# A change to a kernel

A Trainium2 kernel in raw Bass. Each change is traced through the code before it is run; then its result is given, and at the end why.

## The inputs

From the reference program:

~~~python
kernel_name = 'mk_perceiver_d1_seqx_r4_1ae3d5'
~~~

The reference program's inputs, by name, type and shape:

~~~text
x: float32 [2, 64, 256]
ctx_1024: float32 [2, 1024, 256]
L0_xattn_Wq: float32 [256, 1024]
L0_xattn_Wkv: float32 [256, 2048]
L0_xattn_null_key: float32 [64]
L0_xattn_null_value: float32 [64]
L0_xattn_Wout: float32 [1024, 256]
L0_xattn_bout: float32 [256]
L0_attn_Wq: float32 [256, 256]
L0_attn_Wk: float32 [256, 256]
L0_attn_Wv: float32 [256, 512]
L0_attn_Wg: float32 [256, 512]
L0_attn_Wgk1: float32 [256, 16]
L0_attn_Wgk2: float32 [16, 256]
L0_attn_bgk2: float32 [256]
L0_attn_Wo: float32 [512, 256]
L0_attn_g_norm_weight: float32 [128]
L0_ffn_wg: float32 [256, 8]
L0_ffn_fc1_w: float32 [8, 1024, 256]
L0_ffn_fc1_b: float32 [8, 1024]
L0_ffn_fc2_w: float32 [8, 1024, 256]
L0_ffn_fc2_b: float32 [8, 256]
L0_ffn_ln_gamma: float32 [256]
L0_ffn_ln_beta: float32 [256]
~~~

## The kernel

This version passes the check below. Parts that the changes do not touch are left out, as marked.

~~~python
from contextlib import ExitStack
import numpy as np
import concourse.bass as bass
from concourse import mybir
F32 = mybir.dt.float32
F32R = mybir.dt.float32r
BF16 = mybir.dt.bfloat16
U32 = mybir.dt.uint32
ALU = mybir.AluOpType
ACT = mybir.ActivationFunctionType
AX = mybir.AxisListType
P = 128
B, S, D = 2, 64, 256
NK = 1024
H, DH = 16, 64
INNER = H * DH
DC = D // P
CK = 256
NC = NK // CK
KT = CK // P
G = 2
HG = H // G
PG = HG // 2
NPAIR = H // 2
PK = PG // KT
LH, LDK, LDV, LR = 4, 64, 128, 16
LEVELS = [32, 16, 8, 4, 2, 1]
NL = len(LEVELS)
GATE_NORM = 16.0
E, FH = 8, 1024
FC = FH // P
N_TOK = B * S
CAP = 2 * int(1.25 * ((N_TOK + E - 1) // E))
SLOTS = 64
LN_EPS = 1e-5
GATE_EPS = 1.1920929e-07
assert B * S == P and CAP <= SLOTS
C_EYE, C_ONES, C_STRICT, C_IOTA8, C_FIRST, C_MASK, C_DECAY, C_SLOT = 0, 128, 256, 384, 392, 400, 784, 1552
C_WIDTH = C_SLOT + E * SLOTS
# ... lines 40 to 47 left out
    for n, half in enumerate(LEVELS):
        block, right = t // (2 * half), t // half % 2 == 1
        edge = block * 2 * half + half
        cols = t[right]
# ... lines 52 to 59 left out
def block_kernel(nc, a, out):
    with ExitStack() as whole:
        def sem(name):
            return whole.enter_context(nc.semaphore(name))
        def alloc(stack, name, shape, dt=F32):
            return stack.enter_context(nc.sbuf_tensor(name, shape, dt))
        ps = whole.enter_context(nc.psum_tensor("ps", [P, 8, 512], F32))
        def keep(name, shape, dt=F32):
            return alloc(whole, name, shape, dt)
        const = keep("const", [P, C_WIDTH])
# ... lines 70 to 99 left out
        attn_a = ExitStack()
        w_k_stage = alloc(attn_a, "w_k_stage", [P, G, DC, INNER // G])
        stage_t = alloc(attn_a, "stage_t", [P, 2, DC, CK])
        stage_n = alloc(attn_a, "stage_n", [P, 2, KT, D])
        w_k_h = alloc(attn_a, "w_k_h", [P, G, DC, INNER // G], F32R)
        w_k_l = alloc(attn_a, "w_k_l", [P, G, DC, INNER // G], F32R)
        ctxT_h = alloc(attn_a, "ctxT_h", [P, 2, DC, CK], F32R)
        ctxT_l = alloc(attn_a, "ctxT_l", [P, 2, DC, CK], F32R)
        keys = alloc(attn_a, "keys", [P, 2, PG, CK])
        ctx_h = alloc(attn_a, "ctx_h", [P, 2, KT, D], F32R)
        ctx_l = alloc(attn_a, "ctx_l", [P, 2, KT, D], F32R)
        NE = 4
        ex = alloc(attn_a, "ex", [P, NE, 512])
        ex_h = alloc(attn_a, "ex_h", [P, NE, 512], F32R)
        ex_l = alloc(attn_a, "ex_l", [P, NE, 512], F32R)
        q_blk = alloc(attn_a, "q_blk", [P, NPAIR, B, P])
        null_k = alloc(attn_a, "null_k", [P, P])
        null_kt = alloc(attn_a, "null_kt", [P, P])
        qT = alloc(attn_a, "qT", [P, NPAIR, P])
        alloc(attn_a, "rest_of_seven_experts", [P, 4864])
        attn_b = ExitStack()
        w_v = alloc(attn_b, "w_v", [P, DC, INNER])
        w_out = alloc(attn_b, "w_out", [P, FC, D])
        mixT = alloc(attn_b, "mixT", [P, DC, H, B, S])
        ex_sum = alloc(attn_b, "ex_sum", [P, H, B, S])
        w_q = mixT[:, 0].rearrange("p h b s -> p (h b s)").rearrange("p (c n) -> p c n", c=DC)
# ... lines 126 to 184 left out
        ld_ctxT = [sem(f"ld_ctxT{n}") for n in range(B * NC)]
# ... lines 186 to 194 left out
        var_ready = sem("var_ready")
        rstd_ready = sem("rstd_ready")
        xn_ready = sem("xn_ready")
        xnT_psum = sem("xnT_psum")
        xnT_ready = sem("xnT_ready")
        zero_ready = sem("zero_ready")
        q_blk_zero = sem("q_blk_zero")
        q_psum = sem("q_psum")
        q_tanh = sem("q_tanh")
        q_ready = sem("q_ready")
        nk_tanh = sem("nk_tanh")
        null_psum = sem("null_psum")
        null_ready = sem("null_ready")
        wk_high = sem("wk_high")
        wk_ready = sem("wk_ready")
        ctxT_high = sem("ctxT_high")
        ctxT_ready = sem("ctxT_ready")
        ctx_ready = sem("ctx_ready")
        k_psum = sem("k_psum")
        k_ready = sem("k_ready")
        s_psum = sem("s_psum")
        e_ready = sem("e_ready")
        el_ready = sem("el_ready")
        esum_ready = sem("esum_ready")
        mix_done = sem("mix_done")
        mixT_ready = sem("mixT_ready")
# ... lines 221 to 281 left out
        NU = len(units)
        STEPS = NU * KT
        AHEAD = KT + 1
        def mix_bank(half, g):
            return 2 * half + g
        K_BANK, S_BANK = 4, 6
        NULL_BANK = (3, 0)
        Y_BANK = (2, 5)
        def den_bank(g):
            return (4, 6)[g]
        def value_bank(g):
            return (5, 7)[g]
        def w_k_piece(w, i):
            return w[:, i // KT, :, (i % KT) * PK * P:(i % KT + 1) * PK * P]
        block = whole.enter_context(nc.Block())
        @block.sync
        def _(sp):
            def load_ctxT(n):
                if n >= 2:
                    sp.wait_ge(ctxT_ready, n - 1)
                cols = slice(n * CK, (n + 1) * CK)
                sp.dma_start(stage_t[:, n % 2], a["ctxT"][:, cols].rearrange("(c p) n -> p c n", p=P)).then_inc(ld_ctxT[n], 16)
            def load_ctx(n):
                if n >= 2:
                    sp.wait_ge(ctx_ready, n - 1)
                rows = slice(n * CK, (n + 1) * CK)
                sp.dma_start(stage_n[:, n % 2], a["ctx"][rows].rearrange("(t p) d -> p t d", p=P)).then_inc(ld_ctx[n], 16)
            def load_wk(i):
                sp.dma_start(w_k_piece(w_k_stage, i),
                             a["Wkv"][:, i * PK * P:(i + 1) * PK * P].rearrange("(c p) n -> p c n", p=P)).then_inc(ld_wk[i], 16)
            def chunked(name, p=P):
                return a[name].rearrange("(c p) n -> p c n", p=p)
            def in_each_row(name):
                return a[name].rearrange("(o d) -> o d", o=1).broadcast_to([P, a[name].shape[0]])
# ... lines 316 to 319 left out
            for half in range(2):
                cols = slice(half * 512, (half + 1) * 512)
                sp.dma_start(w_q[:, :, cols], chunked("Wq")[:, :, cols]).then_inc(ld_wq[half], 16)
            load_wk(1)
            sp.dma_start(null_k[:], a["null_k"]).then_inc(ld_null, 16)
# ... lines 325 to 330 left out
            sp.dma_start(const[:, C_STRICT:], a["const"][:, C_STRICT:]).then_inc(ld_const, 16)
            sp.dma_start(bout[:], in_each_row("bout")).then_inc(ld_small, 16)
            sp.dma_start(gamma[:], in_each_row("gamma")).then_inc(ld_small, 16)
            sp.dma_start(beta[:], in_each_row("beta")).then_inc(ld_small, 16)
            sp.dma_start(gnorm[:], in_each_row("gnorm")).then_inc(ld_small, 16)
            sp.dma_start(b1[:], a["b1"]).then_inc(ld_small, 16)
            for e in range(E):
                half = SLOTS * (e % 2)
                sp.dma_start(b2[half:half + SLOTS, e // 2, :],
                             a["b2"][e:e + 1, :].broadcast_to([SLOTS, D])).then_inc(ld_small, 16)
            sp.dma_start(w_v[:], a["Wkv"][:, INNER:2 * INNER].rearrange("(c p) n -> p c n", p=P)).then_inc(ld_wv, 16)
            sp.dma_start(w_out[:], chunked("Wout")).then_inc(ld_wv, 16)
            load_ctxT(2)
# ... lines 344 to 352 left out
            for n in range(3, B * NC):
                load_ctxT(n)
                load_ctx(n)
            for e in range(E):
                if e == 0:
                    sp.wait_ge(ctx_ready, B * NC)
                if e == 1:
                    sp.wait_ge(k_psum, STEPS)
                if e == 2:
                    sp.wait_ge(mix_done, STEPS)
                    sp.wait_ge(esum_ready, STEPS)
                if e == 7:
                    sp.wait_ge(wo_psum, 1)
# ... lines 366 to 369 left out
            sp.wait_ge(st_out, 16)
        @block.gpsimd
        def _(pool):
            nc.gpsimd.memset(warmer[:], 0.5).then_inc(warmer_ready, 1)
            nc.gpsimd.memset(minus_half[:], -0.5).then_inc(half_ready, 1)
            pool.wait_ge(half_ready, 1)
            for n in range(3):
                pool.wait_ge(var_ready, n + 1)
                nc.gpsimd.tensor_tensor(stat[:, n, 9:10], stat[:, n, 8:9], minus_half[:, 0:1], ALU.pow).then_inc(rstd_ready, 1)
                if n == 0:
                    nc.gpsimd.memset(ex_sum[:], 0.0).then_inc(zero_ready, 1)
                    pool.wait_ge(zero_ready, 1)
                    pool.wait_ge(null_ready, 2)
                    for r in range(2):
                        row = slice(64 * r, 64 * r + 1)
                        heads = ex_sum[row].rearrange("p (j r) b q -> p r j (b q)", r=2)[:, r]
                        nc.gpsimd.tensor_copy(heads, null_ex[row]).then_inc(null_sums, 1)
                    pool.wait_ge(null_sums, 2)
                    pool.wait_ge(ld_null_v, 16)
                    nc.gpsimd.tensor_scalar(null_ex[:], null_ex[:], null_v[:], None, ALU.mult).then_inc(null_values, 1)
                    pool.wait_ge(ld_const, 16)
                    nc.gpsimd.tensor_copy(strict_b[:], strict).then_inc(triangle_ready, 1)
                    nc.gpsimd.tensor_copy(ones_b[:], ones).then_inc(triangle_ready, 1)
                    pool.wait_ge(wo_psum, 1)
                    nc.gpsimd.memset(lowT[:], 1.0).then_inc(zero_ready, 1)
                    nc.gpsimd.memset(lqT[:], 0.0).then_inc(zero_ready, 1)
                if n == 1:
                    pool.wait_ge(qk_ready, 3)
                    for pair, first, last in ((1, 0, 4), (0, 4, NL), (1, 4, NL)):
                        pool.wait_ge(dec_ready, 2 if first == 0 else 3)
                        nc.gpsimd.tensor_tensor(kx[:, pair, first:last], decay[:, pair, first:last],
                                                lkT[:, pair].unsqueeze(1).broadcast_to([P, last - first, P]),
                                                ALU.mult).then_inc(kx_pool, 1)
                    pool.wait_ge(ms_ready, 1)
                    nc.gpsimd.tensor_tensor(lstat[:, 2], lstat[:, 1], minus_half[:], ALU.pow).then_inc(lr_ready, 1)
                if n == 2:
                    nc.gpsimd.memset(hT[:], 0.0).then_inc(zero_ready, 1)
            pool.wait_ge(var_ready, 4)
            nc.gpsimd.tensor_tensor(stat[:, 3, 9:10], stat[:, 3, 8:9], minus_half[:, 0:1], ALU.pow).then_inc(rstd_ready, 1)
        @block.scalar
        def _(act):
            seq = [0]
            def link(ins):
                seq[0] += 1
                ins.then_inc(act_seq, 1)
                act.wait_ge(act_seq, seq[0])
            def copy(dst, src, done):
                nc.scalar.activation(dst, src, ACT.Copy).then_inc(done, 1)
            def split_wk(i):
                act.wait_ge(ld_wk[i], 16)
                copy(w_k_piece(w_k_h, i), w_k_piece(w_k_stage, i), wk_high)
            def keys_tanh(kp):
                u, i = divmod(kp, KT)
                act.wait_ge(k_psum, kp + 1)
                if u >= 2:
                    act.wait_ge(s_psum, KT * (u - 1))
                src = ps[:, K_BANK + kp % 2].rearrange("p (j n) -> p j n", j=PK)
                nc.scalar.activation(keys[:, u % 2, PK * i:PK * (i + 1)], src, ACT.Tanh).then_inc(k_ready, 1)
            split_wk(0)
            act.wait_ge(ld_ctxT[0], 16)
            copy(ctxT_h[:, 0], stage_t[:, 0], ctxT_high)
            split_wk(1)
            act.wait_ge(ld_null, 16)
            nc.scalar.activation(null_kt[:], null_k[:], ACT.Tanh).then_inc(nk_tanh, 1)
            keys_tanh(0)
            for j in range(2):
                act.wait_ge(q_psum, j + 1)
                src = ps[:, 1 + j].rearrange("p (j t) -> p j t", t=P)
                nc.scalar.activation(qT[:, 4 * j:4 * j + 4], src, ACT.Tanh).then_inc(q_tanh, 1)
                split_wk(2 + j)
            keys_tanh(1)
            keys_tanh(2)
            for j in range(2):
                act.wait_ge(null_psum, j + 1)
                nc.scalar.activation(null_ex[:, 4 * j:4 * j + 4], ps[:, NULL_BANK[j]].rearrange("p (j t) -> p j t", t=P),
                                     ACT.Exp, scale=DH ** -0.5).then_inc(null_ready, 1)
            for s in range(STEPS):
                act.wait_ge(s_psum, s + 1)
                r = s % NE
                if s >= NE:
                    act.wait_ge(esum_ready, s - NE + 1)
                    act.wait_ge(mix_done, s - NE + 1)
                nc.scalar.activation(ex[:, r], ps[:, S_BANK + s % 2], ACT.Exp, scale=DH ** -0.5)
                nc.scalar.activation(ex_h[:, r], ps[:, S_BANK + s % 2], ACT.Exp, scale=DH ** -0.5).then_inc(e_ready, 1)
                if s + AHEAD < STEPS:
                    keys_tanh(s + AHEAD)
            act.preload_act_table_set("natural_log_exp_and_others")
            for g in range(G):
                act.wait_ge(mix_done, STEPS - (G - 1 - g) * KT)
                for half in range(DC):
                    copy(mixT[:, half, HG * g:HG * (g + 1), B - 1, :],
# ... lines 461 to 467 left out
            for pair in range(2):
                act.wait_ge(dec_psum, pair + 1)
                nc.scalar.activation(decay[:, pair, 0:4], ps[:, 6 + pair].rearrange("p (l t) -> p l t", t=P), ACT.Exp,
                                     scale=1.0 / GATE_NORM).then_inc(dec_ready, 1)
            act.wait_ge(dec_psum, 3)
            nc.scalar.activation(decay[:, :, 4:NL], ps[:, 2].rearrange("p (j l t) -> p j l t", j=2, t=P), ACT.Exp,
                                 scale=1.0 / GATE_NORM).then_inc(dec_ready, 1)
            act.preload_act_table_set("exp_and_others")
            act.wait_ge(v_psum, 1)
            copy(lv[:], ps[:, 4], v_ready)
            act.wait_ge(g_psum, 1)
            nc.scalar.activation(silu[:, 0], ps[:, 5], ACT.Tanh, scale=0.5).then_inc(gtanh_ready, 1)
            for h in range(LH):
                act.wait_ge(lo_psum, h // 2 + 1)
# ... lines 482 to 489 left out
            act.wait_ge(below_ready, 1)
            nc.scalar.activation(top_exp[:], below[:], ACT.Exp, accum_out=gate_sum[:, 0:1]).then_inc(top_exp_ready, 1)
            act.wait_ge(xd_psum, 1)
            copy(xd[:, :, 0:P], ps[:, 6, 0:DC * P].rearrange("p (c n) -> p c n", c=DC), xd_ready)
            for n in range(E // 2):
# ... lines 495 to 502 left out
                for half in range(2):
# ... lines 504 to 506 left out
                    nc.scalar.activation(ht[:, 4 * half:4 * half + 4], hu[:, 4 * half:4 * half + 4], ACT.Tanh,
                                         scale=0.5).then_inc(ht_ready, 1)
                if n == 0:
                    act.wait_ge(gatedT_psum, 1)
                    copy(gatedT[:], ps[:, 3].rearrange("p (n t) -> p n t", t=P), gatedT_ready)
        @block.vector
        def _(dve):
            V = nc.vector
            seq = [0]
            def link(ins):
                seq[0] += 1
                ins.then_inc(dve_seq, 1)
                dve.wait_ge(dve_seq, seq[0])
            def norm_stats(n, src):
                link(V.bn_stats(stat[:, n, 0:6], src))
                link(V.bn_aggr(stat[:, n, 6:8], stat[:, n, 0:6]))
                V.tensor_scalar(stat[:, n, 8:9], stat[:, n, 7:8], LN_EPS, None, ALU.add).then_inc(var_ready, 1)
            def normalise(n, dst, src):
                dve.wait_ge(rstd_ready, n + 1)
                return V.tensor_scalar(dst, src, stat[:, n, 6:7], stat[:, n, 9:10], ALU.subtract, ALU.mult)
            def low_part(dst, full, high):
                return V.tensor_tensor(dst, full, high.bitcast(F32), ALU.subtract)
            def split_wk(i):
                dve.wait_ge(wk_high, i + 1)
                low_part(w_k_piece(w_k_l, i), w_k_piece(w_k_stage, i), w_k_piece(w_k_h, i)).then_inc(wk_ready, 1)
            def split_ctxT(n):
                r = n % 2
                if n == 0:
                    dve.wait_ge(ctxT_high, 1)
                else:
                    dve.wait_ge(ld_ctxT[n], 16)
                    if n >= 2:
                        dve.wait_ge(k_psum, G * KT * (n - 1))
                    link(V.tensor_copy(ctxT_h[:, r], stage_t[:, r]))
                low_part(ctxT_l[:, r], stage_t[:, r], ctxT_h[:, r]).then_inc(ctxT_ready, 1)
            def split_ctx(n):
                r = n % 2
                dve.wait_ge(ld_ctx[n], 16)
                if n >= 2:
                    dve.wait_ge(mix_done, G * KT * (n - 1))
                link(V.tensor_copy(ctx_h[:, r], stage_n[:, r]))
                low_part(ctx_l[:, r], stage_n[:, r], ctx_h[:, r]).then_inc(ctx_ready, 1)
            def evacuate(u):
                b, c, g = units[u]
                dve.wait_ge(mix_done, KT * (u + 1))
                for half in range(DC):
                    V.tensor_copy(mixT[:, half, HG * g:HG * (g + 1), b, :],
                                  ps[:, mix_bank(half, g)].rearrange("p (h q) -> p h q", q=S)).then_inc(mixT_ready, 1)
            def add_to_sum(s):
                b, c, g = units[s // KT]
                total = ex_sum[:, HG * g:HG * (g + 1), b, :]
                if s == 0:
                    dve.wait_ge(null_sums, 2)
                else:
                    dve.wait_ge(esum_ready, s)
                V.tensor_tensor(total, total, ex[:, s % NE].rearrange("p (h q) -> p h q", q=S),
                                ALU.add).then_inc(esum_ready, 1)
            V.memset(q_blk[:], 0.0).then_inc(q_blk_zero, 1)
            dve.wait_ge(ld_x, 16)
            norm_stats(0, x0[:])
            normalise(0, xn[:], x0[:]).then_inc(xn_ready, 1)
            split_wk(0)
            split_ctxT(0)
            dve.wait_ge(xnT_psum, 1)
            V.tensor_copy(xnT[:], ps[:, 0, 0:DC * P].rearrange("p (c t) -> p c t", c=DC)).then_inc(xnT_ready, 1)
            split_wk(1)
            dve.wait_ge(q_blk_zero, 1)
            for j in range(2):
                for r in range(2):
                    rows, cols = slice(64 * r, 64 * r + 64), slice(S * r, S * r + S)
                    dve.wait_ge(q_tanh, j + 1)
                    V.tensor_copy(q_blk[rows, 4 * j:4 * j + 4, :, cols],
                                  qT[rows, 4 * j:4 * j + 4].rearrange("p j (b q) -> p j b q", b=B)).then_inc(q_ready, 1)
                split_wk(2 + j)
            split_ctx(0)
            split_ctxT(1)
            for s in range(STEPS):
                u, t = divmod(s, KT)
                b, c, g = units[u]
                r = s % NE
                dve.wait_ge(e_ready, s + 1)
                if s >= NE:
                    dve.wait_ge(mix_done, s - NE + 1)
                low_part(ex_l[:, r], ex[:, r], ex_h[:, r]).then_inc(el_ready, 1)
                if s == 1:
                    add_to_sum(0)
                if s >= 1:
                    add_to_sum(s)
                n = b * NC + c
                if t == 0 and g == G - 1 and n + 1 < B * NC:
                    split_ctx(n + 1)
                if t == KT - 1 and g == G - 1 and n + 2 < B * NC:
                    split_ctxT(n + 2)
                if t == 0 and u >= 2 and units[u - 2][1] == NC - 1:
                    evacuate(u - 2)
            dve.wait_ge(ld_small, 16 * (5 + E))
            V.tensor_tensor(x0[:], x0[:], bout[:], ALU.add).then_inc(x0_ready, 1)
            for g in range(G):
                dve.wait_ge(den_psum, g + 1)
                V.reciprocal(share[:, g], ps[:, den_bank(g)].rearrange("p (j t) -> p j t", t=P)).then_inc(share_ready, 1)
            dve.wait_ge(null_values, 1)
            for g in range(G):
# ... lines 609 to 612 left out
                dve.wait_ge(share_ready, g + 1)
                V.tensor_tensor(mine, mine, share[:, g], ALU.mult).then_inc(o_ready, 1)
            dve.wait_ge(wo_psum, 1)
            norm_stats(1, ps[:, 2, 0:D])
# ... lines 617 to 623 left out
            def scaled_queries(r):
                rows = slice(64 * r, 64 * r + 64)
                V.tensor_scalar(lqT[rows, :, r, :], qk[rows, 0], LDK ** -0.5, None, ALU.mult).then_inc(qk_ready, 1)
            scaled_queries(0)
            dve.wait_ge(gln_ready, 1)
            V.scalar_tensor_tensor(out=gate[:, 3], in0=ps[:, 3, D:2 * D], scalar=0.0, in1=gate[:, 2], op0=ALU.min,
                                   op1=ALU.subtract).then_inc(g_ready, 1)
            scaled_queries(1)
            V.tensor_copy(lkT[:], qk[:, 1]).then_inc(qk_ready, 1)
            dve.wait_ge(qk_ready, 3)
            def decayed_queries(pair, levels):
                for n in levels:
                    half = LEVELS[n]
                    right = lqT[:, pair].rearrange("p r (m w l) -> p r m w l", w=2, l=half)[:, :, :, 1, :]
                    dec = decay[:, pair, n].rearrange("p (m w l) -> p m w l", w=2, l=half)[:, :, 1, :]
                    dec = dec.unsqueeze(1).broadcast_to([P, 2, 64 // half, half])
                    V.tensor_tensor(qx[:, pair, n].rearrange("p r (m l) -> p r m l", l=half), right, dec,
                                    ALU.mult).then_inc(qx_ready, 1)
            dve.wait_ge(dec_ready, 1)
            V.tensor_tensor(kx[:, 0, 0:4], decay[:, 0, 0:4], lkT[:, 0].unsqueeze(1).broadcast_to([P, 4, P]),
                            ALU.mult).then_inc(kx_ready, 1)
            decayed_queries(0, range(4))
            dve.wait_ge(dec_ready, 2)
# ... lines 647 to 651 left out
            for pair in range(2):
                V.tensor_tensor(att[:, 2 * pair:2 * pair + 2], ps[:, 0, 256 * pair:256 * pair + 256].rearrange("p (h t) -> p h t", t=P),
                                eye.unsqueeze(1).broadcast_to([P, 2, P]), ALU.mult).then_inc(att_ready, 1)
            for n, half in enumerate(LEVELS):
                dve.wait_ge(lev_psum, 1 + n // 2)
                for pair in range(2):
# ... lines 658 to 662 left out
                    dve.wait_ge(att_ready, 2 * n + pair + 1)
                    V.copy_predicated(dst, mask, src).then_inc(att_ready, 1)
            dve.wait_ge(gtanh_ready, 1)
            link(V.scalar_tensor_tensor(out=silu[:, 1], in0=silu[:, 0], scalar=1.0, in1=ps[:, 5], op0=ALU.add,
# ... lines 667 to 703 left out
            def one_hot(cols):
                link(V.tensor_scalar(onehot[:, cols], slot_no[:, cols], slot[:, 0:1], None, ALU.is_equal))
                V.scalar_tensor_tensor(out=onehot[:, cols], in0=slot_no[:, cols], scalar=slot[:, 1:2],
                                       in1=onehot[:, cols].bitcast(F32), op0=ALU.is_equal, op1=ALU.add).then_inc(oh_ready, 1)
# ... lines 708 to 717 left out
            def gated_one_hot():
                for k in range(2):
                    ins = V.tensor_scalar(gated[:, k], slot_no, slot[:, k:k + 1], gates[:, k:k + 1], ALU.is_equal,
                                          ALU.mult)
                link(ins)
                V.tensor_tensor(gated[:, 0], gated[:, 0], gated[:, 1], ALU.add).then_inc(gated_ready, 1)
            dve.wait_ge(zero_ready, 4)
            def bias_and_silu(n):
# ... lines 726 to 734 left out
                for half in range(2):
# ... lines 736 to 739 left out
                    V.scalar_tensor_tensor(out=hT[:, n % 2, chunks, :, 0:CAP], in0=ht[:, chunks], scalar=1.0,
                                           in1=hu[:, chunks], op0=ALU.add, op1=ALU.mult).then_inc(hT_ready, 1)
            def rows_out(n):
                dve.wait_ge(y_psum, n + 1)
                if n >= 2:
                    dve.wait_ge(c_psum, n - 1)
                V.scalar_tensor_tensor(out=ysb[:, n % 2], in0=ps[:, Y_BANK[n % 2], 0:D], scalar=0.5, in1=b2[:, n],
                                       op0=ALU.mult, op1=ALU.add).then_inc(y_ready, 1)
            bias_and_silu(0)
            gated_one_hot()
# ... lines 750 to 762 left out
            V.scalar_tensor_tensor(out=fin[:, 1], in0=fin[:, 0], scalar=stat[:, 3, 9:10], in1=x2[:],
                                   op0=ALU.mult, op1=ALU.add).then_inc(out_ready, 1)
        @block.tensor
        def _(pe):
            MM = nc.tensor.matmul
            def warm(n, bank):
                for _ in range(n):
                    MM(ps[:, bank], warmer[:, 0:P], warmer[:], start=True, stop=True)
            def transpose_xn(n):
                pe.wait_ge(xn_ready, n + 1)
                for c in range(DC):
                    last = nc.tensor.transpose(ps[:, 0, c * P:(c + 1) * P], xn[:, c * P:(c + 1) * P], eye)
                last.then_inc(xnT_psum, 1)
            def split_product(dst, lhs, rhs, start, stop):
                parts = [(0, 0), (0, 1), (1, 0)]
                for m, (i, j) in enumerate(parts):
                    last = MM(dst, lhs[i], rhs[j], start=start and m == 0, stop=stop and m == len(parts) - 1)
                return last
            def project_keys(kp):
                u, i = divmod(kp, KT)
                b, c, g = units[u]
                n = b * NC + c
                pe.wait_ge(ctxT_ready, n + 1)
                pe.wait_ge(wk_ready, KT * g + i + 1)
                if kp >= 2:
                    pe.wait_ge(k_ready, kp - 1)
                for j in range(PK):
                    cols = slice((PK * i + j) * P, (PK * i + j + 1) * P)
                    for d in range(DC):
                        last = split_product(ps[:, K_BANK + kp % 2, j * CK:(j + 1) * CK],
                                             [w[:, g, d, cols] for w in (w_k_h, w_k_l)],
                                             [x[:, n % 2, d, :] for x in (ctxT_h, ctxT_l)], d == 0, d == DC - 1)
                last.then_inc(k_psum, 1)
            def scores(s):
                u, t = divmod(s, KT)
                b, c, g = units[u]
                pe.wait_ge(k_ready, KT * (u + 1))
                if s >= 2:
                    pe.wait_ge(e_ready, s - 1)
                for j in range(PG):
                    last = MM(ps[:, S_BANK + s % 2, j * P:(j + 1) * P], keys[:, u % 2, j, t * P:(t + 1) * P],
                              q_blk[:, g * PG + j, b, :], start=True, stop=True)
                last.then_inc(s_psum, 1)
            def weighted_sum(s):
                u, t = divmod(s, KT)
                b, c, g = units[u]
                n = b * NC + c
                pe.wait_ge(el_ready, s + 1)
                pe.wait_ge(ctx_ready, n + 1)
                if b == 1 and c == 0 and t == 0:
                    pe.wait_ge(mixT_ready, DC * (g + 1))
                for half in range(DC):
                    cols = slice(half * P, (half + 1) * P)
                    last = split_product(ps[:, mix_bank(half, g)], [x[:, n % 2, t, cols] for x in (ctx_h, ctx_l)],
                                         [x[:, s % NE, :] for x in (ex_h, ex_l)], c == 0 and t == 0,
                                         c == NC - 1 and t == KT - 1)
                last.then_inc(mix_done, 1)
            def denominators(g):
                pe.wait_ge(esum_ready, STEPS - (G - 1 - g) * KT)
                for j in range(PG):
                    for r in range(2):
                        h = HG * g + 2 * j + r
                        last = MM(ps[64 * r:64 * r + 64, den_bank(g), j * P:(j + 1) * P], ones[:, 0:DH],
                                  ex_sum[:, h].rearrange("p b q -> p (b q)"), start=True, stop=True)
                last.then_inc(den_psum, 1)
# ... lines 828 to 840 left out
            def output(g):
                if g == 0:
                    pe.wait_ge(x0_ready, 1)
                    pe.wait_ge(mixT_last, DC)
                    MM(ps[:, 2, 0:D], eye, x0[:], start=True, stop=False)
                pe.wait_ge(o_ready, g + 1)
                for n in range(4 * g, 4 * g + 4):
                    last = MM(ps[:, 2, 0:D], mixedT[:, n], w_out[:, n], start=False, stop=n == FC - 1)
                if g == G - 1:
                    last.then_inc(wo_psum, 1)
# ... lines 851 to 865 left out
            project_keys(1)
            pe.wait_ge(q_tanh, 2)
            pe.wait_ge(nk_tanh, 1)
            for j in range(2):
                MM(ps[:, NULL_BANK[j]], null_kt[:], qT[:, 4 * j:4 * j + 4].rearrange("p j t -> p (j t)"), start=True,
                   stop=True).then_inc(null_psum, 1)
            project_keys(2)
            pe.wait_ge(q_ready, 4)
            LAG = 2
            for s in range(STEPS):
                if s == LAG:
                    pe.wait_ge(null_ready, 2)
                scores(s)
                if s + AHEAD < STEPS:
                    project_keys(s + AHEAD)
                if s == STEPS - 1:
                    pe.wait_ge(k_ready, STEPS)
                    denominators(0)
                if s >= LAG:
                    weighted_sum(s - LAG)
            weighted_sum(STEPS - 2)
            pe.wait_ge(e_ready, STEPS)
            denominators(1)
            weighted_sum(STEPS - 1)
# ... lines 890 to 901 left out
            def queries_or_keys(w, weight):
                for j in range(2):
                    for c in range(DC):
                        last = MM(ps[:, 1, (2 * w + j) * P:(2 * w + j + 1) * P], weight[:, c, j * P:(j + 1) * P],
                                  xnT[:, c], start=c == 0, stop=c == DC - 1)
                return last
            queries_or_keys(0, w_lq)
            pe.wait_ge(low_ready, 1)
            MM(ps[:, 3, D:2 * D], lowT[0:LR + 1], w_gk2[0:LR + 1], start=True, stop=True).then_inc(logit_psum, 1)
            queries_or_keys(1, w_lk).then_inc(qk_psum, 1)
            MM(ps[:, 4], xnT[:, 0], w_lv[:, 0], start=True, stop=False)
            MM(ps[:, 5], xnT[:, 0], w_lg[:, 0], start=True, stop=False)
            pe.wait_ge(g_ready, 1)
            for pair in range(2):
                MM(ps[:, 6 + pair], gate[:, 3, pair * P:(pair + 1) * P], const[:, C_DECAY:C_DECAY + 4 * P], start=True,
                   stop=True).then_inc(dec_psum, 1)
            for pair in range(2):
                last = MM(ps[:, 2, 2 * pair * P:2 * (pair + 1) * P], gate[:, 3, pair * P:(pair + 1) * P],
# ... lines 920 to 924 left out
            last.then_inc(own_psum, 1)
            MM(ps[:, 4], xnT[:, 1], w_lv[:, 1], start=False, stop=True).then_inc(v_psum, 1)
            pe.wait_ge(dec_ready, 2)
            for n in range(NL):
# ... lines 929 to 941 left out
                if n % 2:
                    last.then_inc(lev_psum, 1)
            MM(ps[:, 5], xnT[:, 1], w_lg[:, 1], start=False, stop=True).then_inc(g_psum, 1)
            pe.wait_ge(v_ready, 1)
            for h in range(LH):
# ... lines 947 to 979 left out
            def dispatch(dst, c, cols):
                MM(dst, xn_h[:, c * P:(c + 1) * P], onehot[:, cols], start=True, stop=False)
                return MM(dst, xn_l[:, c * P:(c + 1) * P], onehot[:, cols], start=False, stop=True)
# ... lines 983 to 989 left out
            def up(n):
                for j in range(2):
                    pe.wait_ge(ld_exp[2 * n + j], 32)
                for half in range(2):
                    if n:
                        pe.wait_ge(hid_ready, 2 * (n - 1) + half + 1)
                    for c in range(DC):
                        for j in range(2):
                            e = 2 * n + j
                            last = MM(ps[SLOTS * j:SLOTS * (j + 1), half], xd[:, c, e * SLOTS:(e + 1) * SLOTS],
                                      w1[e][:, c, half * 512:(half + 1) * 512], start=c == 0, stop=c == DC - 1)
                    last.then_inc(f1_psum, 1)
            def turn(n):
                for half in range(2):
                    pe.wait_ge(hid_ready, 2 * n + half + 1)
                    if n:
                        pe.wait_ge(hu_ready, 2 * (n - 1) + half + 1)
                    for c in range(4):
                        last = nc.tensor.transpose(ps[:, 6 + half, c * P:(c + 1) * P],
                                                   hid[:, (4 * half + c) * P:(4 * half + c + 1) * P], eye)
                    last.then_inc(hidT_psum, 1)
            def down(n):
                pe.wait_ge(hT_ready, 2 * n + 2)
                if n >= 2:
                    pe.wait_ge(y_ready, n - 1)
                for c in range(FC):
                    for j in range(2):
                        last = MM(ps[SLOTS * j:SLOTS * (j + 1), Y_BANK[n % 2], 0:D], hT[:, n % 2, c, j], w2[2 * n + j][:, c],
                                  start=c == 0, stop=c == FC - 1)
                last.then_inc(y_psum, 1)
            def combine(n):
                pe.wait_ge(y_ready, n + 1)
                if n == 0:
                    pe.wait_ge(gatedT_ready, 1)
                MM(ps[:, 4, 0:D], gatedT[:, n], ysb[:, n % 2], start=False, stop=n == E // 2 - 1).then_inc(c_psum, 1)
# ... lines 1025 to 1048 left out
_PLAIN = {
# ... lines 1050 to 1054 left out
def kernel(**inputs):
# ... lines 1056 to 1068 left out
    arrays["null_k"], arrays["null_v"] = null_k, np.tile(v["L0_xattn_null_value"], 2)[:, None]
# ... lines 1070 to 1072 left out
    for name, x in arrays.items():
        feed[f"in_{name}"] = x = np.ascontiguousarray(x)
        a[name] = nc.dram_tensor(f"in_{name}", x.shape, mybir.dt.from_np(x.dtype), kind="ExternalInput").ap()
    out = nc.dram_tensor("out_x", (P, D), F32, kind="ExternalOutput").ap()
# ... lines 1077 to 1080 left out
~~~

## The check

Each version is built for the chip and then run in the instruction-level simulator with its race detector on. The run must end, and the outputs must be finite and agree with the reference within bounds. A version can fail by a data race, a semaphore race, a deadlock, NaN or inf, wrong values, a read of memory that it has not written, or a refusal by the build. The simulator fills memory that was never written with NaN and refuses most reads of bytes that still belong to an earlier tile. The race detector takes semaphore waits and drains, with what follows from them, as order. Queue order serves between TensorE's matmuls and transposes, except in the row-tile case below; on another engine it does not order a compute instruction's write after an earlier compute instruction's read, whatever the distance. It also counts as data races, when nothing orders them, two engines on one PSUM bank and 32-partition quadrant, reads included; two matmuls from different row tiles of one tiling mode into one bank and quadrant; and two Pool instructions in which different Q7 cores both read or both write the same 16 partitions, the cores being counted from each operand's start partition. A wait on an engine's compute instruction covers its earlier compute instructions. Most reads of SBUF or PSUM bytes last written under another tensor's name are refused, padding included.

## Change 1, to the kernel above

~~~diff
--- before.py
+++ after.py
@@ -5,6 +5,7 @@
 F32 = mybir.dt.float32
 F32R = mybir.dt.float32r
 BF16 = mybir.dt.bfloat16
+F16 = mybir.dt.float16
 U32 = mybir.dt.uint32
 ALU = mybir.AluOpType
 ACT = mybir.ActivationFunctionType
@@ -24,6 +25,8 @@
 NPAIR = H // 2
 PK = PG // KT
 LH, LDK, LDV, LR = 4, 64, 128, 16
+UNIT = 1024.0
+SCORE_SCALE = DH ** -0.5 / UNIT ** 2
 LEVELS = [32, 16, 8, 4, 2, 1]
 NL = len(LEVELS)
 GATE_NORM = 16.0
@@ -105,18 +108,18 @@
         w_k_l = alloc(attn_a, "w_k_l", [P, G, DC, INNER // G], F32R)
         ctxT_h = alloc(attn_a, "ctxT_h", [P, 2, DC, CK], F32R)
         ctxT_l = alloc(attn_a, "ctxT_l", [P, 2, DC, CK], F32R)
-        keys = alloc(attn_a, "keys", [P, 2, PG, CK])
+        keys = alloc(attn_a, "keys", [P, 2, PG, 2, CK], F16)
         ctx_h = alloc(attn_a, "ctx_h", [P, 2, KT, D], F32R)
         ctx_l = alloc(attn_a, "ctx_l", [P, 2, KT, D], F32R)
         NE = 4
-        ex = alloc(attn_a, "ex", [P, NE, 512])
         ex_h = alloc(attn_a, "ex_h", [P, NE, 512], F32R)
         ex_l = alloc(attn_a, "ex_l", [P, NE, 512], F32R)
-        q_blk = alloc(attn_a, "q_blk", [P, NPAIR, B, P])
+        q_split = alloc(attn_a, "q_split", [P, G, 2, PG, P], F16)
+        q_two = alloc(attn_a, "q_two", [P, G, 2, 2, PG, P], F16)
         null_k = alloc(attn_a, "null_k", [P, P])
         null_kt = alloc(attn_a, "null_kt", [P, P])
         qT = alloc(attn_a, "qT", [P, NPAIR, P])
-        alloc(attn_a, "rest_of_seven_experts", [P, 4864])
+        alloc(attn_a, "rest_of_seven_experts", [P, 5888])
         attn_b = ExitStack()
         w_v = alloc(attn_b, "w_v", [P, DC, INNER])
         w_out = alloc(attn_b, "w_out", [P, FC, D])
@@ -198,10 +201,11 @@
         xnT_psum = sem("xnT_psum")
         xnT_ready = sem("xnT_ready")
         zero_ready = sem("zero_ready")
-        q_blk_zero = sem("q_blk_zero")
+        q_high = sem("q_high")
+        q_low = sem("q_low")
         q_psum = sem("q_psum")
         q_tanh = sem("q_tanh")
-        q_ready = sem("q_ready")
+        ld_q = [sem(f"ld_q{g}") for g in range(G)]
         nk_tanh = sem("nk_tanh")
         null_psum = sem("null_psum")
         null_ready = sem("null_ready")
@@ -209,8 +213,11 @@
         wk_ready = sem("wk_ready")
         ctxT_high = sem("ctxT_high")
         ctxT_ready = sem("ctxT_ready")
+        ctx_high = sem("ctx_high")
         ctx_ready = sem("ctx_ready")
         k_psum = sem("k_psum")
+        k_tanh = sem("k_tanh")
+        k_high = sem("k_high")
         k_ready = sem("k_ready")
         s_psum = sem("s_psum")
         e_ready = sem("e_ready")
@@ -334,6 +341,14 @@
             sp.dma_start(beta[:], in_each_row("beta")).then_inc(ld_small, 16)
             sp.dma_start(gnorm[:], in_each_row("gnorm")).then_inc(ld_small, 16)
             sp.dma_start(b1[:], a["b1"]).then_inc(ld_small, 16)
+            def spread_queries(g):
+                sp.wait_ge(q_low, g + 1)
+                for r in range(2):
+                    for half in range(2):
+                        sp.dma_start(q_two[64 * half:64 * half + 64, g, r],
+                                     q_split[64 * r:64 * r + 64, g]).then_inc(ld_q[g], 16)
+            spread_queries(0)
+            spread_queries(1)
             for e in range(E):
                 half = SLOTS * (e % 2)
                 sp.dma_start(b2[half:half + SLOTS, e // 2, :],
@@ -356,6 +371,7 @@
             for e in range(E):
                 if e == 0:
                     sp.wait_ge(ctx_ready, B * NC)
+                    sp.wait_ge(ctxT_ready, B * NC)
                 if e == 1:
                     sp.wait_ge(k_psum, STEPS)
                 if e == 2:
@@ -373,17 +389,36 @@
             nc.gpsimd.memset(warmer[:], 0.5).then_inc(warmer_ready, 1)
             nc.gpsimd.memset(minus_half[:], -0.5).then_inc(half_ready, 1)
             pool.wait_ge(half_ready, 1)
+            def low_part(dst, full, high):
+                return nc.gpsimd.tensor_tensor(dst, full, high.bitcast(F32), ALU.subtract)
+            def low_wk(i):
+                pool.wait_ge(wk_high, i + 1)
+                low_part(w_k_piece(w_k_l, i), w_k_piece(w_k_stage, i), w_k_piece(w_k_h, i)).then_inc(wk_ready, 1)
+            def low_ctxT(n):
+                pool.wait_ge(ctxT_high, n + 1)
+                low_part(ctxT_l[:, n % 2], stage_t[:, n % 2], ctxT_h[:, n % 2]).then_inc(ctxT_ready, 1)
+            def low_ctx(n):
+                pool.wait_ge(ctx_high, n + 1)
+                low_part(ctx_l[:, n % 2], stage_n[:, n % 2], ctx_h[:, n % 2]).then_inc(ctx_ready, 1)
             for n in range(3):
                 pool.wait_ge(var_ready, n + 1)
                 nc.gpsimd.tensor_tensor(stat[:, n, 9:10], stat[:, n, 8:9], minus_half[:, 0:1], ALU.pow).then_inc(rstd_ready, 1)
                 if n == 0:
                     nc.gpsimd.memset(ex_sum[:], 0.0).then_inc(zero_ready, 1)
+                    low_wk(2)
+                    low_wk(3)
+                    low_ctxT(1)
                     pool.wait_ge(zero_ready, 1)
                     pool.wait_ge(null_ready, 2)
                     for r in range(2):
                         row = slice(64 * r, 64 * r + 1)
                         heads = ex_sum[row].rearrange("p (j r) b q -> p r j (b q)", r=2)[:, r]
                         nc.gpsimd.tensor_copy(heads, null_ex[row]).then_inc(null_sums, 1)
+                    low_ctx(0)
+                    for n in range(1, B * NC):
+                        low_ctx(n)
+                        if n + 1 < B * NC:
+                            low_ctxT(n + 1)
                     pool.wait_ge(null_sums, 2)
                     pool.wait_ge(ld_null_v, 16)
                     nc.gpsimd.tensor_scalar(null_ex[:], null_ex[:], null_v[:], None, ALU.mult).then_inc(null_values, 1)
@@ -423,8 +458,14 @@
                 act.wait_ge(k_psum, kp + 1)
                 if u >= 2:
                     act.wait_ge(s_psum, KT * (u - 1))
-                src = ps[:, K_BANK + kp % 2].rearrange("p (j n) -> p j n", j=PK)
-                nc.scalar.activation(keys[:, u % 2, PK * i:PK * (i + 1)], src, ACT.Tanh).then_inc(k_ready, 1)
+                full = ps[:, K_BANK + kp % 2]
+                nc.scalar.activation(full, full, ACT.Tanh).then_inc(k_tanh, 1)
+                act.wait_ge(k_tanh, kp + 1)
+                for r in range(2):
+                    rows = slice(64 * r, 64 * r + 64)
+                    nc.scalar.activation(keys[rows, u % 2, PK * i:PK * (i + 1), r],
+                                         full[rows].rearrange("p (j n) -> p j n", j=PK), ACT.Copy,
+                                         scale=UNIT).then_inc(k_high, 1)
             split_wk(0)
             act.wait_ge(ld_ctxT[0], 16)
             copy(ctxT_h[:, 0], stage_t[:, 0], ctxT_high)
@@ -438,19 +479,19 @@
                 nc.scalar.activation(qT[:, 4 * j:4 * j + 4], src, ACT.Tanh).then_inc(q_tanh, 1)
                 split_wk(2 + j)
             keys_tanh(1)
-            keys_tanh(2)
             for j in range(2):
                 act.wait_ge(null_psum, j + 1)
                 nc.scalar.activation(null_ex[:, 4 * j:4 * j + 4], ps[:, NULL_BANK[j]].rearrange("p (j t) -> p j t", t=P),
                                      ACT.Exp, scale=DH ** -0.5).then_inc(null_ready, 1)
+            keys_tanh(2)
             for s in range(STEPS):
                 act.wait_ge(s_psum, s + 1)
                 r = s % NE
                 if s >= NE:
-                    act.wait_ge(esum_ready, s - NE + 1)
                     act.wait_ge(mix_done, s - NE + 1)
-                nc.scalar.activation(ex[:, r], ps[:, S_BANK + s % 2], ACT.Exp, scale=DH ** -0.5)
-                nc.scalar.activation(ex_h[:, r], ps[:, S_BANK + s % 2], ACT.Exp, scale=DH ** -0.5).then_inc(e_ready, 1)
+                full = ps[:, S_BANK + s % 2]
+                nc.scalar.activation(ex_h[:, r], full, ACT.Exp, scale=SCORE_SCALE)
+                nc.scalar.activation(full, full, ACT.Exp, scale=SCORE_SCALE).then_inc(e_ready, 1)
                 if s + AHEAD < STEPS:
                     keys_tanh(s + AHEAD)
             act.preload_act_table_set("natural_log_exp_and_others")
@@ -529,23 +570,32 @@
             def split_wk(i):
                 dve.wait_ge(wk_high, i + 1)
                 low_part(w_k_piece(w_k_l, i), w_k_piece(w_k_stage, i), w_k_piece(w_k_h, i)).then_inc(wk_ready, 1)
-            def split_ctxT(n):
-                r = n % 2
-                if n == 0:
-                    dve.wait_ge(ctxT_high, 1)
-                else:
-                    dve.wait_ge(ld_ctxT[n], 16)
-                    if n >= 2:
-                        dve.wait_ge(k_psum, G * KT * (n - 1))
-                    link(V.tensor_copy(ctxT_h[:, r], stage_t[:, r]))
-                low_part(ctxT_l[:, r], stage_t[:, r], ctxT_h[:, r]).then_inc(ctxT_ready, 1)
-            def split_ctx(n):
-                r = n % 2
+            def high_ctxT(n):
+                dve.wait_ge(ld_ctxT[n], 16)
+                if n >= 2:
+                    dve.wait_ge(k_psum, G * KT * (n - 1))
+                V.tensor_copy(ctxT_h[:, n % 2], stage_t[:, n % 2]).then_inc(ctxT_high, 1)
+            def high_ctx(n):
                 dve.wait_ge(ld_ctx[n], 16)
                 if n >= 2:
                     dve.wait_ge(mix_done, G * KT * (n - 1))
-                link(V.tensor_copy(ctx_h[:, r], stage_n[:, r]))
-                low_part(ctx_l[:, r], stage_n[:, r], ctx_h[:, r]).then_inc(ctx_ready, 1)
+                V.tensor_copy(ctx_h[:, n % 2], stage_n[:, n % 2]).then_inc(ctx_high, 1)
+            def split_queries(g):
+                dve.wait_ge(q_tanh, g + 1)
+                full = qT[:, PG * g:PG * (g + 1)]
+                V.tensor_scalar(q_split[:, g, 0], full, UNIT, None, ALU.mult).then_inc(q_high, 1)
+                dve.wait_ge(q_high, g + 1)
+                V.scalar_tensor_tensor(out=q_split[:, g, 1], in0=full, scalar=UNIT, in1=q_split[:, g, 0], op0=ALU.mult,
+                                       op1=ALU.subtract).then_inc(q_low, 1)
+            def low_keys(kp):
+                u, i = divmod(kp, KT)
+                for r in range(2):
+                    mine, other = slice(64 * r, 64 * r + 64), slice(64 - 64 * r, 128 - 64 * r)
+                    dve.wait_ge(k_high, 2 * kp + r + 1)
+                    V.scalar_tensor_tensor(out=keys[other, u % 2, PK * i:PK * (i + 1), r],
+                                           in0=ps[mine, K_BANK + kp % 2].rearrange("p (j n) -> p j n", j=PK), scalar=UNIT,
+                                           in1=keys[mine, u % 2, PK * i:PK * (i + 1), r], op0=ALU.mult,
+                                           op1=ALU.subtract).then_inc(k_ready, 1)
             def evacuate(u):
                 b, c, g = units[u]
                 dve.wait_ge(mix_done, KT * (u + 1))
@@ -559,27 +609,23 @@
                     dve.wait_ge(null_sums, 2)
                 else:
                     dve.wait_ge(esum_ready, s)
-                V.tensor_tensor(total, total, ex[:, s % NE].rearrange("p (h q) -> p h q", q=S),
+                V.tensor_tensor(total, total, ps[:, S_BANK + s % 2].rearrange("p (h q) -> p h q", q=S),
                                 ALU.add).then_inc(esum_ready, 1)
-            V.memset(q_blk[:], 0.0).then_inc(q_blk_zero, 1)
             dve.wait_ge(ld_x, 16)
             norm_stats(0, x0[:])
             normalise(0, xn[:], x0[:]).then_inc(xn_ready, 1)
             split_wk(0)
-            split_ctxT(0)
+            dve.wait_ge(ctxT_high, 1)
+            low_part(ctxT_l[:, 0], stage_t[:, 0], ctxT_h[:, 0]).then_inc(ctxT_ready, 1)
             dve.wait_ge(xnT_psum, 1)
             V.tensor_copy(xnT[:], ps[:, 0, 0:DC * P].rearrange("p (c t) -> p c t", c=DC)).then_inc(xnT_ready, 1)
             split_wk(1)
-            dve.wait_ge(q_blk_zero, 1)
-            for j in range(2):
-                for r in range(2):
-                    rows, cols = slice(64 * r, 64 * r + 64), slice(S * r, S * r + S)
-                    dve.wait_ge(q_tanh, j + 1)
-                    V.tensor_copy(q_blk[rows, 4 * j:4 * j + 4, :, cols],
-                                  qT[rows, 4 * j:4 * j + 4].rearrange("p j (b q) -> p j b q", b=B)).then_inc(q_ready, 1)
-                split_wk(2 + j)
-            split_ctx(0)
-            split_ctxT(1)
+            split_queries(0)
+            high_ctxT(1)
+            low_keys(0)
+            split_queries(1)
+            low_keys(1)
+            high_ctx(0)
             for s in range(STEPS):
                 u, t = divmod(s, KT)
                 b, c, g = units[u]
@@ -587,16 +633,20 @@
                 dve.wait_ge(e_ready, s + 1)
                 if s >= NE:
                     dve.wait_ge(mix_done, s - NE + 1)
-                low_part(ex_l[:, r], ex[:, r], ex_h[:, r]).then_inc(el_ready, 1)
+                low_part(ex_l[:, r], ps[:, S_BANK + s % 2], ex_h[:, r]).then_inc(el_ready, 1)
                 if s == 1:
                     add_to_sum(0)
                 if s >= 1:
                     add_to_sum(s)
+                if s == 0:
+                    low_keys(2)
+                if s + AHEAD < STEPS:
+                    low_keys(s + AHEAD)
                 n = b * NC + c
                 if t == 0 and g == G - 1 and n + 1 < B * NC:
-                    split_ctx(n + 1)
+                    high_ctx(n + 1)
                 if t == KT - 1 and g == G - 1 and n + 2 < B * NC:
-                    split_ctxT(n + 2)
+                    high_ctxT(n + 2)
                 if t == 0 and u >= 2 and units[u - 2][1] == NC - 1:
                     evacuate(u - 2)
             dve.wait_ge(ld_small, 16 * (5 + E))
@@ -785,7 +835,7 @@
                 pe.wait_ge(ctxT_ready, n + 1)
                 pe.wait_ge(wk_ready, KT * g + i + 1)
                 if kp >= 2:
-                    pe.wait_ge(k_ready, kp - 1)
+                    pe.wait_ge(k_ready, 2 * (kp - 1))
                 for j in range(PK):
                     cols = slice((PK * i + j) * P, (PK * i + j + 1) * P)
                     for d in range(DC):
@@ -796,12 +846,18 @@
             def scores(s):
                 u, t = divmod(s, KT)
                 b, c, g = units[u]
-                pe.wait_ge(k_ready, KT * (u + 1))
+                pe.wait_ge(k_ready, 2 * KT * (u + 1))
+                if u < G:
+                    pe.wait_ge(ld_q[g], 64)
                 if s >= 2:
-                    pe.wait_ge(e_ready, s - 1)
+                    pe.wait_ge(el_ready, s - 1)
+                    pe.wait_ge(esum_ready, s - 1)
                 for j in range(PG):
-                    last = MM(ps[:, S_BANK + s % 2, j * P:(j + 1) * P], keys[:, u % 2, j, t * P:(t + 1) * P],
-                              q_blk[:, g * PG + j, b, :], start=True, stop=True)
+                    for r in range(2):
+                        for part in range(2):
+                            last = MM(ps[:, S_BANK + s % 2, (2 * j + r) * S:(2 * j + r + 1) * S],
+                                      keys[:, u % 2, j, r, t * P:(t + 1) * P],
+                                      q_two[:, g, r, part, j, b * S:(b + 1) * S], start=part == 0, stop=part == 1)
                 last.then_inc(s_psum, 1)
             def weighted_sum(s):
                 u, t = divmod(s, KT)
@@ -870,7 +926,6 @@
                 MM(ps[:, NULL_BANK[j]], null_kt[:], qT[:, 4 * j:4 * j + 4].rearrange("p j t -> p (j t)"), start=True,
                    stop=True).then_inc(null_psum, 1)
             project_keys(2)
-            pe.wait_ge(q_ready, 4)
             LAG = 2
             for s in range(STEPS):
                 if s == LAG:
@@ -879,7 +934,7 @@
                 if s + AHEAD < STEPS:
                     project_keys(s + AHEAD)
                 if s == STEPS - 1:
-                    pe.wait_ge(k_ready, STEPS)
+                    pe.wait_ge(k_ready, 2 * STEPS)
                     denominators(0)
                 if s >= LAG:
                     weighted_sum(s - LAG)
~~~

### Trace

1. The diff, hunk by hunk.
- Constants: F16, UNIT = 1024, SCORE_SCALE = DH**-0.5 / UNIT².
- Buffers: `keys` becomes F16 [P,2,PG,2,CK]; `ex` and `q_blk` go; `q_split` and `q_two` come; the filler grows from 4864 to 5888.
- Semaphores: `q_high`, `q_low`, `ld_q`, `ctx_high`, `k_tanh`, `k_high` are new; `q_blk_zero` and `q_ready` go.
- SP: `spread_queries` issues four DMAs per g; expert 0 gains a ctxT_ready wait.
- Pool: `low_wk(2..3)`, `low_ctxT(1..7)` and `low_ctx(0..7)` take over from DVE.
- ACT: `keys_tanh` runs in place in banks 4/5 and then copies into keys. Exp writes ex_h and then overwrites banks 6/7 in place. `keys_tanh(2)` moves behind the null exps.
- DVE: `split_queries`, `low_keys`, `high_*`; sums and low parts now read banks 6/7.
- PE: k_ready counts double, score products are 64 columns wide, and banks 6/7 are freed by el_ready and esum_ready.

2. Space, in bytes per partition. `ex` removes 4·512·4 = 8192 and `q_blk` 8·2·128·4 = 8192. `q_split` adds 2·2·4·128·2 = 4096, `q_two` adds 8192, the filler adds 4096. `keys` stays at 2·4·2·256·2 = 8192. The net is zero.

3. Are the score values right? ACT writes high keys to rows 64r..64r+63 of plane r; `low_keys` writes low keys to the other 64 rows of plane r. Both halves of `q_two[:, g, r, part]` receive `q_split[64r:64r+64, g]`, part by part. The two 128-row products sum (kh+kl)·qh and (kh+kl)·ql, scaled by UNIT²; SCORE_SCALE undoes that. Each 64-column group runs start to stop before the next begins, so a later start that clears the bank's bits only meets finished groups. All 128 rows of `keys` and `q_two` are written before reading: k_ready reaches 4 for u = 0, and ld_q[g] reaches 64 from four DMAs of 16. The value arithmetic holds.

4. Operand legality. ACT writes to PSUM in `full` are F32, which the Trainium skill's PSUM page permits. `low_keys` has one PSUM input and one SBUF input. Pool's `low_part` touches SBUF only. No refusal is seen.

5. K banks. For kp = 0: PE k_psum 1; ACT Tanh in place with k_tanh, then `act.wait_ge(k_tanh, kp + 1)` before the two copies. That wait orders the copies behind the write. DVE r = 0 waits k_high 1 and reads rows 0–63 while ACT may still read rows 64–127: different quadrants. `project_keys(2)` waits k_ready 2, meaning both parts of `low_keys(0)`. At kp = 31 PE has waited k_ready 60. Banks 4/5 close on `pe.wait_ge(k_ready, 2 * (kp - 1))`. For key slots at u ≥ 2, `act.wait_ge(s_psum, KT * (u - 1))` comes first and DVE inherits it through k_high.

6. Can the main loop deadlock? `scores(0)` needs k_ready 4, from `low_keys(0)` and `(1)` ahead of the DVE loop. DVE s = 0 then does `low_keys(2)` and `low_keys(3)`; PE issues `project_keys(3)` after `scores(0)`, and ACT does `keys_tanh(3)` after exp 0. `scores(2)` needs k_ready 8, el_ready 1 and esum_ready 1; the last comes at DVE s = 1, which needs only `scores(1)`. At a middle step s = 10, `scores(10)` waits el and esum 9, both served by DVE step 8. At s = 31 the count of 30 comes from step 29. No cycle appears there. The SP order around lines 325–330 and 344–352 is partly left out; nothing printed closes a cycle.

7. Pool's inner `for n in range(1, B * NC)` reuses the outer name. It ends with n = 7, so `if n == 1` and `if n == 2` are false in that pass, and the outer loop rebinds n to 1 next. It is harmless.

8. Removed waits. The esum_ready wait on ACT protected `ex`, which is gone; ex_h and ex_l are protected by `mix_done, s - NE + 1`. PE's former e_ready wait on banks 6/7 becomes el_ready and esum_ready at s−1, which covers both DVE readers and, through e_ready, ACT.

9. Neighbours on ACT in the step loop:
`nc.scalar.activation(ex_h[:, r], full, ACT.Exp, scale=SCORE_SCALE)`
`nc.scalar.activation(full, full, ACT.Exp, scale=SCORE_SCALE).then_inc(e_ready, 1)`
The first reads all 512 columns of bank 6 at s = 0. The second writes those same bytes. Does anything sit between them? The first increments no semaphore, and ACT waits on nothing between the two. The preceding code wrote `ex` in SBUF here, so both instructions only read PSUM. The check says queue order on an engine other than TensorE does not order a write after an earlier read, whatever the distance. The pair is therefore an unordered read and write of `ps[:, 6]` at s = 0, of `ps[:, 7]` at s = 1, and so on through s = 31. By contrast, the Tanh pair in `keys_tanh` is write-then-read and has its k_tanh wait. Later waits on e_ready cover both instructions but come too late to order the two between themselves.

10. Two producers on wk_ready. DVE counts pieces 0 and 1, Pool 2 and 3. `project_keys(1)` waits wk_ready ≥ 2. Pool's piece 2 waits wk_high 3, which ACT raises after q_psum 1; that rests on xnT_ready, raised by DVE before `split_wk(1)`. On the printed lines nothing puts DVE's piece 1 ahead of Pool's piece 2, so the second count could come from either. The PE lines 851–865 are left out, and in ordinary timing DVE's piece 1 finishes far earlier. This is a second possible fault, of the semaphore kind.
ctxT_ready does not share it: Pool's n = 1 waits ctxT_high 2, which DVE raises after its own n = 0 part.

11. Ranking. The read-then-overwrite of the score bank by two adjacent ACT instructions stands on every schedule and is named by the check's own rule. The wk_ready ambiguity lies earlier in the run but depends on unprinted order and on timing. Values, space and waits otherwise hold. The forecast is a data race on PSUM bank 6 at the first step, with a semaphore race on wk_ready as the alternative.

Verdict before the run: it fails with a data race (chance of passing: 10 in 100).

### Result

The version failed with a semaphore race.

~~~text
SemaphoreRace: Pool (I-158) increments semaphore 161:wk_ready from 2 to 3 and is not ordered after PE (I-1265)'s wait for it >= 2, which can be met by DVE (I-663) (incremented it to 2) and also by this update: on hardware the wait may pass after either.
~~~

## Trying a fix

Step 10 found it: `low_wk(2)` (I-158) raises wk_ready without an order behind DVE's second increment (I-663), counted by PE's wait (I-1265). Pool must wait for the counted increments. The patch also orders step 9's score reads, and Pool's one-row copies at partition 64 against neighbouring full-width instructions.

~~~diff
--- before.py
+++ after.py
@@ -394,4 +394,5 @@
             def low_wk(i):
                 pool.wait_ge(wk_high, i + 1)
+                pool.wait_ge(wk_ready, i)
                 low_part(w_k_piece(w_k_l, i), w_k_piece(w_k_stage, i), w_k_piece(w_k_h, i)).then_inc(wk_ready, 1)
             def low_ctxT(n):
@@ -409,4 +410,5 @@
                     low_wk(3)
                     low_ctxT(1)
+                    pool.wait_ge(ctxT_ready, 2)
                     pool.wait_ge(zero_ready, 1)
                     pool.wait_ge(null_ready, 2)
@@ -415,4 +417,5 @@
                         heads = ex_sum[row].rearrange("p (j r) b q -> p r j (b q)", r=2)[:, r]
                         nc.gpsimd.tensor_copy(heads, null_ex[row]).then_inc(null_sums, 1)
+                    pool.wait_ge(null_sums, 2)
                     low_ctx(0)
                     for n in range(1, B * NC):
@@ -420,5 +423,4 @@
                         if n + 1 < B * NC:
                             low_ctxT(n + 1)
-                    pool.wait_ge(null_sums, 2)
                     pool.wait_ge(ld_null_v, 16)
                     nc.gpsimd.tensor_scalar(null_ex[:], null_ex[:], null_v[:], None, ALU.mult).then_inc(null_values, 1)
@@ -491,5 +493,5 @@
                     act.wait_ge(mix_done, s - NE + 1)
                 full = ps[:, S_BANK + s % 2]
-                nc.scalar.activation(ex_h[:, r], full, ACT.Exp, scale=SCORE_SCALE)
+                link(nc.scalar.activation(ex_h[:, r], full, ACT.Exp, scale=SCORE_SCALE))
                 nc.scalar.activation(full, full, ACT.Exp, scale=SCORE_SCALE).then_inc(e_ready, 1)
                 if s + AHEAD < STEPS:
~~~

Pool's third wk_ready increment now follows both DVE increments, and `link` finishes each score read before the overwrite. For the copy at partition 64, core 0 works where core 4 does in full-width instructions; waits on ctxT_ready 2 and null_sums 2 now separate them. DVE and earlier Pool instructions supply these counts, so no printed cycle arises. Left-out loads or numerical bounds could still hide a fault, but a pass is likelier. Chance of passing: 77 in 100.

The patched version passed the check.

The run confirms the patch as a whole; it was not run on a chip. Waiting for `wk_ready` 2 cures the named fault; Pool's piece 2 can then no longer start before DVE's piece 1 has ended. The increment that the try calls Pool's third is the third of the count and the first of Pool's two. The try's "must wait for the counted increments" is too strict: ordering Pool's increment after PE's wait for 2 would also have met the rule. The wait for 3 before piece 3 is on Pool's own instruction and adds order that the message does not ask for. A separate count for Pool's pieces was another place to mend. No run tested the `ctxT_ready` and `null_sums` edits alone, so neither is proven necessary.

## Why change 1 failed

The rule decides: an update that could also meet a wait must be ordered after that wait or after the increments that it counted. Before the change DVE made all four `wk_ready` increments from one queue, in piece order. Pool's wait on `wk_high` counts only ACT's copies, and no printed line puts the copy that it waits for behind DVE's piece 1.

The fault could show on a chip as a read by PE of piece 1 of `w_k_l` before DVE has written it: the Trainium skill's architecture overview says engines run in parallel and synchronize only through semaphores, so Pool may overtake DVE. That order was not run.

The trace in hindsight. Step 10 named the cause, then step 11 ranked it second as resting "on unprinted order and on timing". Timing does not excuse it: no printed wait of Pool before its piece 2 leads to DVE's piece 1, which DVE issues after the `xnT_ready` copy that step 10 itself cites. Finishing "far earlier" is not an order.

The message names the semaphore, and the patched version already holds the `link` between the two exps. By the check's stated rule on a write after an earlier read the pair is unordered, so nothing printed refutes step 9; the forecast built on it named the wrong fault.

Step 10's clearance of `ctxT_ready` stands: Pool's first increment follows DVE's through `ctxT_high` 2. The trace did not examine Pool's one-row copies at partition 64 beside its full-width instructions. By the check's rule on Q7 cores they need an order, but no run tried them without the added waits and with `wk_ready` mended.

Step 6 is wrong that the first `esum_ready` increment "needs only `scores(1)`": `add_to_sum(0)` also waits for `null_sums` 2 from Pool. Pool's copies wait in turn for ACT's null exps, and in the patched version for `ctxT_ready` 2. ACT issues those exps, and DVE issues `high_ctxT(1)`, ahead of their step loops, so this closes no printed cycle.

To carry over. When part of a counted sequence moves to another engine, check each increment against every wait for at least a count that does not count it but that it could also meet: it must be ordered after that wait or after the increments that the wait counted. Being usually earlier is not an order.
